# A change to a kernel

A Trainium2 kernel in Tile for eight cores. Each change is traced through the code before it is run; then its result is given, and at the end why.

## The inputs

From the reference program:

~~~python
kernel_name = 'mk_adj_resnorm_d4_adj_r2_817e0f'
~~~

The reference program's inputs, by name, type and shape, before any split over the cores:

~~~text
x: bfloat16 [2048, 256]
adj: bfloat16 [2048, 2048]
L0_gnn_W: bfloat16 [4, 64, 64]
L0_gnn_V: bfloat16 [4, 2, 64, 1]
L0_gnn_enc_bn_gamma: bfloat16 [256]
L0_gnn_enc_bn_beta: bfloat16 [256]
L0_gnn_enc_mlp_W: bfloat16 [256, 256]
L0_gnn_enc_mlp_b: bfloat16 [256]
L0_gnn_enc_mlp_bn_gamma: bfloat16 [256]
L0_gnn_enc_mlp_bn_beta: bfloat16 [256]
L0_gnn_dec_mlp_W: bfloat16 [256, 256]
L0_gnn_dec_mlp_b: bfloat16 [256]
L0_gnn_dec_mlp_bn_gamma: bfloat16 [256]
L0_gnn_dec_mlp_bn_beta: bfloat16 [256]
L1_gnn_W: bfloat16 [256, 256]
L2_gnn_Wq: bfloat16 [256, 256]
L2_gnn_bq: bfloat16 [256]
L2_gnn_Wk: bfloat16 [256, 256]
L2_gnn_bk: bfloat16 [256]
L2_gnn_Wv: bfloat16 [256, 256]
L2_gnn_bv: bfloat16 [256]
L3_gnn_W: bfloat16 [256, 256]
L3_gnn_b: bfloat16 [256]
~~~

## The kernel

This version passes the check below.

~~~python
import concourse.bass as bass
from concourse import mybir
from concourse.masks import make_identity
CORES = ("core_a", "core_b", "hbm")
AF = mybir.ActivationFunctionType
OP = mybir.AluOpType
AX = mybir.AxisListType
BF = mybir.dt.bfloat16
F32 = mybir.dt.float32
I32 = mybir.dt.int32
ET = mybir.EngineType
EPS_BN = 1e-6
EPS_LN = 1e-5
EPS_DEG = 1e-8
def input_shard_spec():
    return {"x": (CORES, None), "adj": (CORES, None)}
def kernel(tc, ins, outs):
    nc = tc.nc
    groups = [list(range(8))]
    out = outs[0]
    with tc.sbuf_pool(name="sb", bufs=1) as sb:
        def tile(shape, dt, name, tag=None, bufs=1):
            return sb.tile(shape, dt, name=name, tag=tag or name, bufs=bufs)
        recv = {}
        half = ([128, 8, 256], BF)
        for name, (shape, dt) in dict(
            f2=([128, 8, 256], BF), xw=([128, 8, 2, 4, 66], BF), st1=([128, 8, 12], F32),
            st2=([128, 8, 12], F32), h0=half, h1=half, st3=([128, 8, 12], F32), x10=half, x11=half,
            x2t0=half, x2t1=half, v=([128, 8, 2, 256], BF), x30=half, x31=half, o0=half, o1=half,
        ).items():
            recv[name] = tile(shape, dt, "g_" + name)
        names = list(recv)
        with tc.collective(replica_groups=groups, shared_outs=[t[120:128] if n == "f2" else t[:] for n, t in recv.items()], sems=len(names)) as cc:
            def gather(name, src, pattern="R p f -> S p R f", dst=None):
                sem = cc.sems[names.index(name)]
                dst = recv[name][:] if dst is None else dst
                inc = cc.remote_dma_broadcast_einops(dst, src, remote_sem=sem, repeat=pattern)
                cc.wait_inc(sem, inc, acquire=[dst])
                return recv[name]
            with tc.manual_schedule(engines={ET.PE, ET.DVE, ET.Activation}):
                body(tc, nc, sb, tile, ins, out, gather, recv)
def body(tc, nc, sb, tile, ins, out, gather, recv):
    V, S, PE, G = nc.vector, nc.scalar, nc.tensor, nc.gpsimd
    def ts(out, in0, s1, op0, s2=None, op1=None):
        if op1 is None:
            V.tensor_scalar(out=out, in0=in0, scalar1=s1, scalar2=None, op0=op0)
        else:
            V.tensor_scalar(out=out, in0=in0, scalar1=s1, scalar2=s2, op0=op0, op1=op1)
    def tt(out, a, b, op, eng=None):
        (eng or V).tensor_tensor(out=out, in0=a, in1=b, op=op)
    def stt(out, a, s, b, op0, op1):
        V.scalar_tensor_tensor(out=out, in0=a, scalar=s, in1=b, op0=op0, op1=op1)
    wl = tile([128, 2, 64], BF, "wl")
    nc.scalar.dma_start(out=wl[:], in_=ins["L0_gnn_W"][:, :, :].rearrange("(c h) d e -> (h d) c e", h=2))
    vb = tile([128, 2, 2, 64], BF, "vb")
    for hh, eng in enumerate((nc.sync, nc.scalar)):
        eng.dma_start(out=vb[hh * 64:(hh + 1) * 64].rearrange("p c k e -> p c (k e)"),
                      in_=ins["L0_gnn_V"][:, :, :, :].rearrange("(c t) k d o -> t c (k d o)", t=2)[hh:hh + 1].to_broadcast([64, 2, 128]))
    x = tile([128, 2, 256], BF, "x")
    nc.sync.dma_start(out=x[:], in_=ins["x"][:, :].rearrange("(c p) f -> p c f", p=128))
    adj = tile([128, 2, 2048], BF, "adj")
    for q in range(2):
        nc.sync.dma_start(out=adj[:, :, q * 1024:(q + 1) * 1024], in_=ins["adj"][:, q * 1024:(q + 1) * 1024].rearrange("(c p) j -> p c j", p=128))
    wnames = ["L0_gnn_enc_mlp_W", "L0_gnn_dec_mlp_W", "L1_gnn_W", "L2_gnn_Wq", "L2_gnn_Wk", "L2_gnn_Wv", "L3_gnn_W"]
    vec_names = ["L0_gnn_enc_bn_gamma", "L0_gnn_enc_bn_beta", "L0_gnn_enc_mlp_b", "L0_gnn_enc_mlp_bn_gamma",
                 "L0_gnn_enc_mlp_bn_beta", "L0_gnn_dec_mlp_b", "L0_gnn_dec_mlp_bn_gamma", "L0_gnn_dec_mlp_bn_beta",
                 "L2_gnn_bq"]
    nv = len(vec_names)
    wall = tile([128, len(wnames), 2, 256], BF, "wall")
    wload = {n: wall[:, k] for k, n in enumerate(wnames)}
    vecs = tile([16, 256], BF, "vecs")
    rows = tile([1, 2, 256], BF, "rows")
    ones = tile([128, 128], BF, "ones")
    V.memset(ones[:], 1.0)
    warm = tile([128, 2], F32, "warm")
    S.activation(warm[:], ones[:, 0:2], AF.Sigmoid)
    ident = tile([128, 128], BF, "ident")
    make_identity(nc, ident[:])
    f2g = recv["f2"]
    G.memset(f2g[0:96], 0.0)
    G.memset(f2g[96:120], 0.0)
    wv = tile([128, 2, 3, 128], BF, "wv")
    V.memset(wv[:], 0.0)
    bd = tile([128, 2, 128], BF, "bd")
    V.memset(bd[:], 0.0)
    xwo = tile([128, 2, 4, 66], BF, "xwo")
    V.memset(xwo[:, :, :, 64:66], 1.0)
    identf = tile([128, 8], F32, "identf")
    V.tensor_copy(identf[:], ident[:, 120:128])
    onecol = tile([128, 1], F32, "onecol")
    V.tensor_reduce(out=onecol[:], in_=identf[:, 4:8], axis=AX.X, op=OP.add)
    ident2 = tile([128, 128], BF, "ident2")
    ts(ident2[:], ident[:], 2.0, OP.mult)
    with tc.psum_pool(name="psA", bufs=1) as ps:
        def ptile(shape, dt, tag, bufs):
            return ps.tile(shape, dt, name=tag, tag=tag, bufs=bufs)
        def small(shape, dt):
            return ptile(shape, dt, "small", 2)
        px = small([128, 2, 2, 128], BF)
        for fc in range(2):
            for c in range(2):
                PE.transpose(px[:, fc, c, :], x[:, c, fc * 128:(fc + 1) * 128], ident[:])
        xt = tile([128, 2, 256], BF, "xt")
        S.copy(xt[:], px[:].rearrange("p a b c -> p a (b c)"))
        wvm = tile([128, 2, 2, 64], F32, "wvm")
        wvr = tile([128, 2, 2], F32, "wvr")
        tt(wvm[:], vb[:], wl[:].unsqueeze(2).to_broadcast([128, 2, 2, 64]), OP.mult)
        V.tensor_reduce(out=wvr[:], in_=wvm[:], axis=AX.X, op=OP.add)
        wvf = wv[:].rearrange("p a k b -> p (a k b)")
        for hh in range(2):
            rws = slice(hh * 64, (hh + 1) * 64)
            o = 120 + hh
            V.tensor_copy(wvf[rws, o:o + 387:386], wvr[rws, :, 1])
        for hh in range(2):
            rws = slice(hh * 64, (hh + 1) * 64)
            o = (1 + hh) * 128 + 124 + hh
            V.tensor_copy(wvf[rws, o:o + 387:386], wvr[rws, :, 0])
        p = small([128, 256], F32)
        for c in range(2):
            PE.matmul(p[:], lhsT=wv[:, c, 0, :], rhs=xt[:, c, :], start=(c == 0), stop=(c == 1))
        f2 = tile([128, 256], BF, "f2")
        ts(f2[:], p[:], onecol[:, 0:1], OP.add)
        gather("f2", f2[120:128], dst=f2g[120:128])
        f1 = tile([128, 4, 256], BF, "f1", "f1")
        for c in range(2):
            p = small([128, 2, 256], F32)
            for hh in range(2):
                PE.matmul(p[:, hh, :], lhsT=wv[:, c, 1 + hh, :], rhs=xt[:, c, :], start=True, stop=True)
            if c == 0:
                tt(f1[:, 0:2, :], p[:], identf[:, 0:2].unsqueeze(2).to_broadcast([128, 2, 256]), OP.add)
            else:
                for hh in range(2):
                    S.activation(f1[:, 2 + hh, :], p[:, hh, :], AF.Identity, bias=identf[:, 2 + hh:3 + hh])
        for hh in range(2):
            rws = slice(hh * 64, (hh + 1) * 64)
            V.tensor_copy(bd[rws, :, hh * 64:(hh + 1) * 64], wl[rws, :, :])
        p = small([128, 2, 2, 128], F32)
        for c in range(2):
            for fc in range(2):
                PE.matmul(p[:, c, fc, :], lhsT=xt[:, fc, c * 128:(c + 1) * 128], rhs=bd[:, fc, :], start=True, stop=True)
        S.copy(xwo[:, :, :, 0:64], p[:].rearrange("p c f (h d) -> p c (f h) d", d=64))
        xwg = gather("xw", xwo[:], pattern="R p c h d -> S p R c h d")
        V.memset(wall[:, :, 0, 0:1], 0.0)
        for n in wnames[:2]:
            nc.sync.dma_start(out=wload[n], in_=ins[n][:, :].rearrange("(c p) f -> p c f", p=128))
        for k, n in enumerate(vec_names):
            nc.sync.dma_start(out=vecs[k:k + 1, :], in_=ins[n][:].unsqueeze(0))
        for n in wnames[2:]:
            nc.sync.dma_start(out=wload[n], in_=ins[n][:, :].rearrange("(c p) f -> p c f", p=128))
        for k, n in enumerate(("L2_gnn_bv", "L3_gnn_b")):
            nc.sync.dma_start(out=rows[:, k, :], in_=ins[n][:].unsqueeze(0))
        adjt = tile([128, 16, 256], BF, "adjt")
        def adj_transpose(q, c, copy):
            p = small([128, 4, 128], BF)
            for k in range(4):
                jc = 4 * q + k
                PE.transpose(p[:, k, :], adj[:, c, jc * 128:(jc + 1) * 128], ident[:])
            copy(adjt[:, 4 * q:4 * q + 4, c * 128:(c + 1) * 128], p[:])
        et = [tile([128, 16, 256], BF, "et%d" % h) for h in range(4)]
        nm01 = tile([128, 16, 256], BF, "nm01")
        dg = [tile([128, 2, 128], BF, "dg%d" % h) for h in range(4)]
        nmax = tile([128, 4, 2], BF, "nmax")
        wrow = tile([128, 4, 2], BF, "wrow")
        mxs, zs = {}, {}
        def z_group(g):
            h, q = divmod(g, 4)
            z = ptile([128, 4, 256], F32, "z", 2)
            for k in range(4):
                jc = 4 * q + k
                PE.matmul(z[:, k, :], lhsT=f2g[:, jc // 2, (jc % 2) * 128:(jc % 2 + 1) * 128], rhs=f1[:, h, :], start=True, stop=True)
            S.activation(et[h][:, 4 * q:4 * q + 4, :], z[:], AF.Sigmoid)
        def prod(h, q, eng=None):
            sl = slice(4 * q, 4 * q + 4)
            tt(et[h][:, sl, :], et[h][:, sl, :], adjt[:, sl, :], OP.mult, eng)
        def tree(h, n, eng=None):
            if n == 8:
                mx = mxs[h] = tile([128, 8, 256], BF, "mx%d" % h, "mx", 2)
                tt(mx[:], et[h][:, 0:8, :], et[h][:, 8:16, :], OP.max, eng)
            else:
                mx = mxs[h]
                tt(mx[:, 0:n, :], mx[:, 0:n, :], mx[:, n:2 * n, :], OP.max, eng)
        pmx = {}
        def max_transpose(h):
            p = pmx[h] = small([128, 2, 128], BF)
            for c in range(2):
                PE.transpose(p[:, c, :], mxs[h][:, 0, c * 128:(c + 1) * 128], ident[:])
        def max_diag(h):
            nm = tile([128, 2], F32, "nm%d" % h)
            V.tensor_reduce(out=nm[:], in_=pmx[h][:], axis=AX.X, op=OP.max, negate=True)
            ts(nmax[:, h, :], nm[:], 0.0, OP.min)
            for c in range(2):
                ts(dg[h][:, c, :], ident[:], nmax[:, h, c:c + 1], OP.mult)
        mbs = {}
        def max_bcast(h):
            p = small([128, 256], F32)
            PE.matmul(p[:], lhsT=ones[:], rhs=dg[h][:].rearrange("p c i -> p (c i)"), start=True, stop=True)
            mb = mbs[h] = tile([128, 256], BF, "mb%d" % h)
            V.tensor_copy(mb[:], p[:])
        def sub(h, q):
            sl = slice(4 * q, 4 * q + 4)
            tt(et[h][:, sl, :], et[h][:, sl, :], mbs[h][:].unsqueeze(1).to_broadcast([128, 4, 256]), OP.add)
        def exp_sb(h, q):
            S.activation(et[h][:, 8 * q:8 * q + 8, :], et[h][:, 8 * q:8 * q + 8, :], AF.Exp)
        def exp_ps(h, q):
            db = dg[h][:].rearrange("p c i -> p (c i)").unsqueeze(1).to_broadcast([128, 2, 256])
            z = ptile([128, 4, 256], F32, "z", 2)
            for k in range(2):
                jc = 4 * q + 2 * k
                PE.matmul(z[:, 2 * k:2 * k + 2, :], lhsT=ident[:], rhs=et[h][:, jc:jc + 2, :], start=True, stop=False)
                PE.matmul(z[:, 2 * k:2 * k + 2, :], lhsT=ones[:], rhs=db, start=False, stop=True)
            S.activation(et[h][:, 4 * q:4 * q + 4, :], z[:], AF.Exp)
        acc, nmx = [], []
        def nonedge(c, qs):
            if 0 in qs:
                nmx.append(ptile([128, 4, 66], F32, "acc", 2))
            for jc in qs:
                PE.matmul(nmx[c][:], lhsT=nm01[:, jc, c * 128:(c + 1) * 128],
                          rhs=xwg[:, jc // 2, jc % 2, :, :].rearrange("p h d -> p (h d)"), start=(jc == 0), stop=(jc == 15))
        def att(h, c):
            if len(acc) <= c:
                acc.append(ptile([128, 4, 66], F32, "acc", 2))
            for jc in range(16):
                PE.matmul(acc[c][:, h, 0:65], lhsT=et[h][:, jc, c * 128:(c + 1) * 128],
                          rhs=xwg[:, jc // 2, jc % 2, h, 0:65], start=(jc == 0), stop=(jc == 15))
        nmxs = tile([128, 2, 4, 66], F32, "nmxs")
        araw = tile([128, 2, 4, 66], F32, "araw")
        def correct(h):
            for c in range(2):
                stt(araw[:, c, h, 0:65], nmxs[:, c, h, 0:65], wrow[:, h, c:c + 1], acc[c][:, h, 0:65], OP.mult, OP.subtract)
        r = tile([128, 2, 4], F32, "r")
        flag = tile([128, 2], F32, "flag")
        xa = tile([128, 2, 4, 64], BF, "xa")
        def finish(h0, h1):
            ts(r[:, :, h0:h1], araw[:, :, h0:h1, 64], -0.5, OP.min)
            V.reciprocal(r[:, :, h0:h1], r[:, :, h0:h1])
            for c in range(2):
                tt(xa[:, c, h0:h1], araw[:, c, h0:h1, 0:64], r[:, c, h0:h1].unsqueeze(2).to_broadcast([128, h1 - h0, 64]), OP.mult)
        def edge_only(h, q, eng=None):
            sl = slice(4 * q, 4 * q + 4)
            tt(et[h][:, sl, :], et[h][:, sl, :], nm01[:, sl, :], OP.mult, eng)
        adj_transpose(0, 0, V.tensor_copy)
        adj_transpose(0, 1, V.tensor_copy)
        z_group(0)
        z_group(1)
        for q in range(1, 4):
            for c in range(2):
                adj_transpose(q, c, V.tensor_copy)
            z_group(q + 1)
        for q in range(4):
            prod(0, q)
        ts(nm01[:], adjt[:], 0.0, OP.is_equal)
        for g in range(5, 10):
            z_group(g)
        tree(0, 8)
        prod(1, 0)
        tree(0, 4)
        tree(0, 2)
        prod(1, 1)
        tree(0, 1)
        for q in range(4):
            nonedge(0, range(4 * q, 4 * q + 4))
            z_group(10 + q)
        max_transpose(0)
        max_diag(0)
        prod(1, 2)
        prod(1, 3)
        z_group(14)
        max_bcast(0)
        z_group(15)
        tree(1, 8)
        for q in range(4):
            prod(2, q, G)
        sub(0, 0)
        tree(1, 4)
        sub(0, 1)
        tree(1, 2)
        V.tensor_copy(nmxs[:, 0], nmx[0][:])
        tree(1, 1)
        nonedge(1, range(0, 16))
        max_transpose(1)
        max_diag(1)
        sub(0, 2)
        sub(0, 3)
        V.tensor_copy(nmxs[:, 1], nmx[1][:])
        for q in range(2):
            exp_sb(0, q)
        exp_ps(1, 0)
        exp_ps(1, 1)
        prod(3, 2, G)
        prod(3, 3, G)
        prod(3, 0)
        prod(3, 1)
        tree(3, 8)
        tree(3, 4)
        tree(3, 2)
        tree(3, 1)
        for c in range(2):
            att(0, c)
        exp_ps(1, 2)
        exp_ps(1, 3)
        max_transpose(3)
        max_diag(3)
        tree(2, 8)
        tree(2, 4)
        tree(2, 2)
        tree(2, 1)
        S.activation(wrow[:, 0:2, :], nmax[:, 0:2, :], AF.Exp)
        exp_ps(3, 0)
        exp_ps(3, 1)
        for c in range(2):
            att(1, c)
        exp_ps(3, 2)
        exp_ps(3, 3)
        max_transpose(2)
        max_diag(2)
        max_bcast(2)
        for q in range(4):
            sub(2, q)
        ts(nm01[:], nm01[:], 0.0, OP.is_equal)
        S.activation(wrow[:, 2:4, :], nmax[:, 2:4, :], AF.Exp)
        for q in range(2):
            exp_sb(2, q)
        for q in range(4):
            edge_only(0, q, G)
        correct(0)
        correct(1)
        finish(0, 2)
        for c in range(2):
            att(3, c)
        pd = small([128, 2], F32)
        for c in range(2):
            for jc in range(16):
                PE.matmul(pd[:, c:c + 1], lhsT=adjt[:, jc, c * 128:(c + 1) * 128], rhs=ones[:, 0:1], start=(jc == 0), stop=(jc == 15))
        dd = tile([128, 4], F32, "dd")
        ts(dd[:, 0:2], pd[:], 1.0, OP.add)
        ts(dd[:, 2:4], pd[:], EPS_DEG, OP.add)
        for c in range(2):
            att(2, c)
        correct(3)
        correct(2)
        finish(2, 4)
    with tc.psum_pool(name="psB", bufs=1, reuse_waits="tile") as ps:
        def small(shape, dt):
            return ps.tile(shape, dt, name="small", tag="small", bufs=4)
        def big(shape, dt):
            return ps.tile(shape, dt, name="big", tag="big", bufs=2)
        def wtile(shape, dt):
            return ps.tile(shape, dt, name="wt", tag="wt", bufs=1)
        hp = ps.tile([128, 512], F32, name="heat", tag="heat", bufs=1)
        def heat(n, gate=None):
            if gate is not None:
                PE.matmul(hp[0:1, 0:8], lhsT=gate.bitcast(BF)[:, 1:2], rhs=adj[:, 0, 0:8], start=True, stop=True)
            for k in range(n):
                PE.matmul(hp[:], lhsT=ident[:], rhs=adj[:, k % 2, 0:512], start=True, stop=True)
        def transposed(n):
            wt = tile([128, 2, 256], BF, "t_" + n)
            p = wtile([128, 2, 2, 128], BF)
            for a in range(2):
                for b in range(2):
                    PE.transpose(p[:, b, a, :], wload[n][:, a, b * 128:(b + 1) * 128], ident[:])
            S.copy(wt[:], p[:].rearrange("p a b c -> p a (b c)"))
            return wt
        def to_cols(src):
            res = []
            for fc in range(2):
                p = small([128, 2, 128], BF)
                for c in range(2):
                    PE.transpose(p[:, c, :], src[:, c, fc * 128:(fc + 1) * 128], ident[:])
                res.append(p[:].rearrange("p a b -> p (a b)"))
            return res
        def rsqrt_steps(out, var, eps, fold, name):
            n = out.shape[1]
            t = tile([128, 6, n], F32, name + "_rs")
            v, y, f, u, q = (t[:, k, :] for k in range(5))
            return [
                lambda: ts(v, var, eps, OP.add) if isinstance(eps, float) else tt(v, var, eps, OP.add),
                lambda: ts(y.bitcast(I32), v.bitcast(I32), -0.5, OP.mult, float(0x5F1FFFF9), OP.add),
                lambda: tt(u, y, y, OP.mult),
                lambda: ts(f, y, -0.6941095198745708, OP.mult) if fold is None else stt(f, y, -0.6941095198745708, fold, OP.mult, OP.mult),
                lambda: tt(u, u, v, OP.mult),
                lambda: stt(q, u, -3.346113, u, OP.add, OP.mult),
                lambda: stt(q, q, 4.440480, u, OP.add, OP.mult),
                lambda: stt(out, q, -3.533617, f, OP.add, OP.mult),
            ]
        def rsqrt(out, var, eps, fold, name):
            for step in rsqrt_steps(out, var, eps, fold, name):
                step()
        p = wtile([128, 2, 16], BF)
        for c in range(2):
            PE.transpose(p[:, c, 0:nv], vecs[0:nv, c * 128:(c + 1) * 128], ident[0:nv, 0:nv])
        vt = tile([128, 2, 16], F32, "vt")
        S.copy(vt[:, :, 0:nv], p[:, :, 0:nv])
        def vec(n):
            return vt[:, :, vec_names.index(n)]
        def bn_send(tag, srcs):
            st = tile([128, 2, 6], F32, "st_" + tag)
            for c in range(2):
                V.bn_stats(st[:, c, :], srcs[c])
            return gather(tag, st[:].rearrange("p a b -> p (a b)"))
        def bn_coef(tag, g, gamma, beta):
            mv = tile([128, 2, 2], F32, "mv_" + tag)
            sc = tile([128, 2], F32, "s_" + tag)
            nmean = tile([128, 2], F32, "nmean_" + tag)
            gv = g[:].rearrange("p r (c k) -> p c r k", c=2)
            for c in range(2):
                V.bn_aggr(mv[:, c, :], gv[:, c])
            heat(4, mv[:, 1, 1:2])
            steps = rsqrt_steps(sc[:], mv[:, :, 1], EPS_BN, vec(gamma), "bn_" + tag)
            for step in steps[:2]:
                step()
            ts(nmean[:], mv[:, :, 0], -1.0, OP.mult)
            for step in steps[2:]:
                step()
            t = tile([128, 2], F32, "t_" + tag)
            for c in range(2):
                stt(t[:, c:c + 1], nmean[:, c:c + 1], sc[:, c:c + 1], vec(beta)[:, c:c + 1], OP.mult, OP.add)
            return [sc[:, c:c + 1] for c in range(2)], [t[:, c:c + 1] for c in range(2)]
        def affine(dst, src, s, t):
            ts(dst[:, 0, :], src[0], s[0], OP.mult, t[0], OP.add)
            S.activation(dst[:, 1, :], src[1], AF.Identity, bias=t[1], scale=s[1])
        def linear_t(w, src, add=None):
            res = []
            for ec in range(2):
                p = small([128, 256], F32)
                if add is not None:
                    PE.matmul(p[:], lhsT=ident[:], rhs=add[:, ec, :], start=True, stop=False)
                for k in range(2):
                    PE.matmul(p[:], lhsT=w[:, k, ec * 128:(ec + 1) * 128], rhs=src[:, k, :], start=(add is None and k == 0), stop=(k == 1))
                res.append(p)
            return res
        def elu(dst, u, full, b, name):
            m = tile([128, 2, 256], F32, name + "_m", "elu_m", 1)
            e = tile([128, 2, 256], F32, name + "_e", "elu_e", 1)
            d = tile([128, 2, 256], F32, name + "_d", "elu_d", 1)
            if b is None:
                ts(m[:, 0], u[0][:], 0.0, OP.min)
                S.activation(m[:, 1], u[1][:], AF.Relu, scale=-1.0)
                bm = [-1.0, -1.0]
            else:
                ts(m[:, 0], u[0][:], b[0][:, 0:1], OP.add, 0.0, OP.min)
                S.activation(m[:, 1], u[1][:], AF.Relu, bias=b[2][:, 1:2], scale=-1.0)
                bm = [b[1][:, c:c + 1] for c in range(2)]
            heat(3, m[:, 0, 0:1])
            S.activation(e[:, 0], m[:, 0], AF.Exp)
            S.activation(e[:, 1], m[:, 1], AF.Exp, scale=-1.0)
            stt(d[:, 0], full[0][:], bm[0], m[:, 0], OP.add, OP.subtract)
            stt(d[:, 1], full[1][:], bm[1], m[:, 1], OP.add, OP.add)
            for c in range(2):
                tt(dst[:, c], d[:, c], e[:, c], OP.add)
        def bias_cols(n):
            t = tile([128, 2, 2], F32, "b_" + n)
            ts(t[:, 0, :], vec(n), -1.0, OP.add)
            ts(t[:, 1, :], vec(n), -1.0, OP.mult)
            return vec(n), t[:, 0, :], t[:, 1, :]
        xct = to_cols(xa[:].rearrange("p c h d -> p c (h d)"))
        g1 = bn_send("st1", xct)
        wenct = transposed("L0_gnn_enc_mlp_W")
        wdect = transposed("L0_gnn_dec_mlp_W")
        wqt = transposed("L2_gnn_Wq")
        wkt = transposed("L2_gnn_Wk")
        heat(2)
        for q in range(4):
            edge_only(2, q, G)
        ddi = tile([128, 4], F32, "ddi")
        steps = rsqrt_steps(ddi[:], dd[:], 0.0, None, "deg")
        for k in range(2):
            edge_only(1, k)
            for step in steps[4 * k:4 * k + 4]:
                step()
        s1, t1 = bn_coef("st1", g1, "L0_gnn_enc_bn_gamma", "L0_gnn_enc_bn_beta")
        xnt = tile([128, 2, 256], BF, "xnt")
        affine(xnt, xct, s1, t1)
        benc = bias_cols("L0_gnn_enc_mlp_b")
        bdec = bias_cols("L0_gnn_dec_mlp_b")
        u = linear_t(wenct, xnt)
        full = linear_t(wenct, xnt, xnt)
        for q in range(2, 4):
            edge_only(1, q)
        ht = tile([128, 2, 256], BF, "ht")
        elu(ht, u, full, benc, "elu1")
        hr = tile([128, 2, 256], BF, "hr")
        hg = []
        for c in range(2):
            p = small([128, 2, 128], BF)
            for fc in range(2):
                PE.transpose(p[:, fc, :], ht[:, fc, c * 128:(c + 1) * 128], ident[:])
            (V.tensor_copy if c else S.copy)(hr[:, c, :], p[:].rearrange("p a b -> p (a b)"))
            hg.append(gather("h%d" % c, hr[:, c, :]))
            if c == 0:
                g2 = bn_send("st2", [ht[:, c, :] for c in range(2)])
        for q in range(4):
            edge_only(3, q)
        w3t = transposed("L3_gnn_W")
        heat(3)
        p = wtile([128, 2, 128], BF)
        for c in range(2):
            PE.transpose(p[:, c, :], bd[:, c, :], ident[:])
        bdt = tile([128, 2, 128], BF, "bdt")
        S.copy(bdt[:], p[:])
        ts(flag[:], araw[:, :, 0, 64], -0.5, OP.is_lt)
        rp = tile([128, 2, 4], F32, "rp")
        stt(rp[:], r[:], -1.0, flag[:].unsqueeze(2).to_broadcast([128, 2, 4]), OP.mult, OP.mult)
        dfl = tile([128, 2, 128], BF, "dfl")
        for c in range(2):
            ts(dfl[:, c, :], ident[:], flag[:, c:c + 1], OP.mult)
        pf = wtile([128, 256], F32)
        PE.matmul(pf[:], lhsT=ones[:], rhs=dfl[:].rearrange("p c i -> p (c i)"), start=True, stop=True)
        s2, t2 = bn_coef("st2", g2, "L0_gnn_enc_mlp_bn_gamma", "L0_gnn_enc_mlp_bn_beta")
        t2f = tile([128, 2, 256], F32, "t2f", "f1")
        for c in range(2):
            ts(t2f[:, c, :], pf[:], t2[c], OP.mult)
        di = [ddi[:, k:k + 1] for k in range(4)]
        dsq = tile([128, 4], F32, "dsq")
        tt(dsq[:], dd[:], ddi[:], OP.mult)
        edd = tile([128, 4], F32, "edd")
        ts(edd[:], dd[:], EPS_LN, OP.mult)
        yr = tile([128, 2, 4, 64], BF, "yr")
        ac = [big([128, 4, 64], F32) for c in range(2)]
        for cj in range(2):
            for c in range(2):
                for h in range(4):
                    for rk in range(8):
                        PE.matmul(ac[c][:, h, :], lhsT=et[h][:, 2 * rk + cj, c * 128:(c + 1) * 128],
                                  rhs=hg[cj][:, rk, h * 64:(h + 1) * 64], start=(cj == 0 and rk == 0 and h == 0), stop=(cj == 1 and rk == 7),
                                  skip_group_check=True)
        for c in range(2):
            tt(yr[:, c], ac[c][:], rp[:, c, :].unsqueeze(2).to_broadcast([128, 4, 64]), OP.mult)
        p = to_cols(yr[:].rearrange("p c h d -> p c (h d)"))
        yt = tile([128, 2, 256], BF, "yt")
        u = []
        for c in range(2):
            stt(yt[:, c, :], p[c], s2[c], t2f[:, c, :], OP.mult, OP.add)
            u.append(small([128, 256], F32))
            PE.matmul(u[c][:], lhsT=bdt[:, c, :], rhs=yt[:, c, :], start=True, stop=True)
        yct = tile([128, 2, 256], BF, "yct")
        elu(yct, u, u, None, "elu2")
        u = linear_t(wdect, yct)
        full = linear_t(wdect, yct, yct)
        gt = tile([128, 2, 256], F32, "gt")
        elu(gt, u, full, bdec, "elu3")
        g3 = bn_send("st3", [gt[:, c, :] for c in range(2)])
        heat(3)
        s3, t3 = bn_coef("st3", g3, "L0_gnn_dec_mlp_bn_gamma", "L0_gnn_dec_mlp_bn_beta")
        zt = tile([128, 2, 256], BF, "zt")
        affine(zt, [gt[:, c, :] for c in range(2)], s3, t3)
        pre = []
        for c in range(2):
            p = big([128, 256], F32)
            PE.matmul(p[:], lhsT=ident[:], rhs=x[:, c, :], start=True, stop=False, skip_group_check=True)
            pre.append(p)
        for fc in range(2):
            for c in range(2):
                PE.matmul(pre[c][:, fc * 128:(fc + 1) * 128], lhsT=zt[:, fc, c * 128:(c + 1) * 128], rhs=ident[:],
                          start=False, stop=(fc == 1), skip_group_check=True)
        def ln_stats(pre, eps, fold, name, heat=heat):
            mv = tile([128, 2, 2], F32, name + "_mv")
            st = tile([128, 2, 6], F32, name + "_st")
            y = tile([128, 2], F32, name + "_y")
            for c in range(2):
                V.bn_stats(st[:, c, :], pre[c])
            for c in range(2):
                V.bn_aggr(mv[:, c, :], st[:, c, :])
            if name in ("ln1", "ln2", "ln3"):
                heat(4, mv[:, 1, 1:2])
            rsqrt(y[:], mv[:, :, 1], eps, fold, name)
            return [mv[:, c, 0:1] for c in range(2)], y
        def normalize(dst, pre, m, y):
            ts(dst, pre, m, OP.subtract, y, OP.mult)
        m, y = ln_stats([p[:] for p in pre], EPS_LN, ddi[:, 0:2], "ln1")
        x1s = tile([128, 2, 256], BF, "x1s")
        x1g = []
        for c in range(2):
            normalize(x1s[:, c, :], pre[c][:], m[c], y[:, c:c + 1])
            x1g.append(gather("x1%d" % c, x1s[:, c, :]))
        x1q = tile([128, 2, 256], F32, "x1q")
        yq = tile([128, 2], F32, "ln1_yq")
        tt(yq[:], y[:], dd[:, 0:2], OP.mult)
        for c in range(2):
            normalize(x1q[:, c, :], pre[c][:], m[c], yq[:, c:c + 1])
        p = wtile([128, 2, 256], F32)
        for dc in range(2):
            for ec in range(2):
                PE.matmul(p[:, dc, :], lhsT=wqt[:, ec, dc * 128:(dc + 1) * 128], rhs=wkt[:, ec, :], start=(ec == 0), stop=(ec == 1))
        mqk = tile([128, 2, 256], BF, "mqk")
        S.mul(mqk[:], p[:], 1.0 / 16.0)
        bqb = tile([128, 2], BF, "bqb")
        S.copy(bqb[:], vec("L2_gnn_bq"))
        p = wtile([128, 2], F32)
        for kc in range(2):
            for ec in range(2):
                PE.matmul(p[:, kc:kc + 1], lhsT=wkt[:, ec, kc * 128:(kc + 1) * 128], rhs=bqb[:, ec:ec + 1], start=(ec == 0), stop=(ec == 1))
        gb = tile([128, 2], F32, "gb")
        S.mul(gb[:], p[:], 1.0 / 16.0)
        p = wtile([128, 256], F32)
        PE.matmul(p[:], lhsT=ones[0:1, :], rhs=rows[:, 1, :], start=True, stop=True)
        b3b = tile([128, 256], F32, "b3b")
        S.copy(b3b[:], p[:])
        heat(3)
        def adj_times(g, own, name):
            p = [big([128, 256], F32) for fc in range(2)]
            if own is not None:
                for c in range(2):
                    for fc in range(2):
                        PE.matmul(p[fc][:, c * 128:(c + 1) * 128], lhsT=own[:, c, fc * 128:(fc + 1) * 128], rhs=ident[:],
                                  start=(c == 0), stop=False, skip_group_check=True)
            for c in range(2):
                for fc in range(2):
                    for rk in range(8):
                        PE.matmul(p[fc][:], lhsT=g[c][:, rk, fc * 128:(fc + 1) * 128], rhs=adjt[:, 2 * rk + c, :],
                                  start=(own is None and c == 0 and rk == 0), stop=(c == 1 and rk == 7), skip_group_check=True)
            yt = tile([128, 2, 256], BF, name)
            V.tensor_copy(yt[:, 0, :], p[0][:])
            S.copy(yt[:, 1, :], p[1][:])
            return yt
        def linear_r(src, w, add=()):
            ps_ = [small([128, 256], F32) for c in range(2)]
            for c in range(2):
                for k, a in enumerate(add):
                    PE.matmul(ps_[c][:], lhsT=ident[:], rhs=a[:, c, :], start=(k == 0), stop=False)
            for fc in range(2):
                for c in range(2):
                    PE.matmul(ps_[c][:], lhsT=src[:, fc, c * 128:(c + 1) * 128], rhs=w[:, fc, :], start=(fc == 0 and not add), stop=(fc == 1))
            return ps_
        y1t = adj_times(x1g, x1s, "y1t")
        p = linear_r(y1t, wload["L1_gnn_W"])
        pre = tile([128, 2, 256], F32, "pre2")
        for c in range(2):
            stt(pre[:, c, :], p[c][:], 0.0, x1q[:, c, :], OP.max, OP.add)
        m, y = ln_stats([pre[:, c, :] for c in range(2)], edd[:, 0:2], None, "ln2")
        x2b = tile([128, 2, 256], BF, "x2b")
        x2t = tile([128, 2, 2, 128], BF, "x2t")
        x2tg = []
        for c in range(2):
            normalize(x2b[:, c, :], pre[:, c, :], m[c], y[:, c:c + 1])
            p = small([128, 2, 128], BF)
            for fc in range(2):
                PE.transpose(p[:, fc, :], x2b[:, c, fc * 128:(fc + 1) * 128], ident[:])
            (V.tensor_copy if c else S.copy)(x2t[:, c], p[:])
            x2tg.append(gather("x2t%d" % c, x2t[:, c].rearrange("p a b -> p (a b)")))
        x2 = tile([128, 2, 256], F32, "x2", "gt")
        p = small([128, 2, 256], F32)
        for kc in range(2):
            for c in range(2):
                for k in range(2):
                    PE.matmul(p[:, kc, c * 128:(c + 1) * 128], lhsT=mqk[:, k, kc * 128:(kc + 1) * 128], rhs=x2t[:, c, k, :], start=(k == 0), stop=(k == 1))
        gtt = tile([128, 2, 256], BF, "gtt")
        for c in range(2):
            ts(gtt[:, c, :], p[:, c, :], gb[:, c:c + 1], OP.add)
        p = small([128, 2, 256], F32)
        for c in range(2):
            for fc in range(2):
                PE.matmul(p[:, c, :], lhsT=x2t[:, c, fc, :], rhs=wload["L2_gnn_Wv"][:, fc, :], start=(fc == 0), stop=False)
            PE.matmul(p[:, c, :], lhsT=ones[0:1, :], rhs=rows[:, 0, :], start=False, stop=True)
        vo = tile([128, 2, 256], BF, "vo")
        S.copy(vo[:], p[:])
        vg = gather("v", vo[:], pattern="R p c f -> S p R c f")
        for c in range(2):
            normalize(x2[:, c, :], pre[:, c, :], m[c], y[:, c:c + 1])
    with tc.psum_pool(name="psC", bufs=1, reuse_waits="tile") as ps:
        pt = tile([128, 16, 2, 128], BF, "pt")
        rs = tile([128, 2], F32, "rs")
        pre = tile([128, 2, 256], F32, "pre3", "x1q")
        sps, nms = {}, {}
        prs = [tile([128, 2048], BF, "pr%d" % c, "mx", 2) for c in range(2)]
        rqs = [tile([128, 4], F32, "rq%d" % c) for c in range(2)]
        mqs = [tile([128, 4], F32, "mq%d" % c) for c in range(2)]
        def score(c, q):
            cj, r4 = divmod(q, 2)
            p = sps[c, q] = ps.tile([128, 512], F32, name="s", tag="s", bufs=5)
            av = adj[:, c, :].rearrange("p (r j i) -> p r j i", j=2, i=128)[:, 4 * r4:4 * r4 + 4, cj, :]
            PE.matmul(p[:], lhsT=ident2[:], rhs=av, start=True, stop=False)
            for kc in range(2):
                kv = x2tg[cj][:].rearrange("p r (k i) -> p r k i", k=2)[:, 4 * r4:4 * r4 + 4, kc, :]
                PE.matmul(p[:], lhsT=gtt[:, kc, c * 128:(c + 1) * 128], rhs=kv, start=False, stop=(kc == 1))
            V.tensor_reduce(out=mqs[c][:, q:q + 1], in_=p[:], axis=AX.X, op=OP.max)
        def row_max(c):
            nms[c] = tile([128, 1], F32, "l2nm%d" % c)
            V.tensor_reduce(out=nms[c][:], in_=mqs[c][:], axis=AX.X, op=OP.max, negate=True)
        tps = {}
        def soft(c, q):
            S.activation(prs[c][:, q * 512:(q + 1) * 512], sps[c, q][:], AF.Exp, bias=nms[c][:, 0:1], accum_out=rqs[c][:, q:q + 1])
        def flip(c, q):
            p = ps.tile([128, 4, 128], BF, name="tp", tag="tp", bufs=2)
            for k in range(4):
                PE.transpose(p[:, k, :], prs[c][:, (4 * q + k) * 128:(4 * q + k + 1) * 128], ident[:])
            V.tensor_copy(pt[:, 4 * q:4 * q + 4, c, :], p[:])
        def attend(c):
            V.tensor_reduce(out=rs[:, c:c + 1], in_=rqs[c][:], axis=AX.X, op=OP.add)
            V.reciprocal(rs[:, c:c + 1], rs[:, c:c + 1])
            p = ps.tile([128, 256], F32, name="o", tag="o", bufs=1)
            for k in range(16):
                cj, rk = divmod(k, 8)
                PE.matmul(p[:], lhsT=pt[:, k, c, :], rhs=vg[:, rk, cj, :], start=(k == 0), stop=(k == 15))
            stt(pre[:, c, :], p[:], rs[:, c:c + 1], x2[:, c, :], OP.mult, OP.add)
        for q in range(4):
            score(0, q)
        row_max(0)
        score(1, 0)
        for q in range(4):
            soft(0, q)
            if q:
                score(1, q)
            flip(0, q)
        row_max(1)
        attend(0)
        for q in range(4):
            soft(1, q)
            flip(1, q)
        attend(1)
    with tc.psum_pool(name="psD", bufs=1, reuse_waits="tile") as ps:
        def small(shape, dt):
            return ps.tile(shape, dt, name="small", tag="small", bufs=3)
        def big(shape, dt):
            return ps.tile(shape, dt, name="big", tag="big", bufs=2)
        hp = ps.tile([128, 512], F32, name="heat", tag="heat", bufs=1)
        def heat(n, gate=None):
            if gate is not None:
                PE.matmul(hp[0:1, 0:8], lhsT=gate.bitcast(BF)[:, 1:2], rhs=adj[:, 0, 0:8], start=True, stop=True)
            for k in range(n):
                PE.matmul(hp[:], lhsT=ident[:], rhs=adj[:, k % 2, 0:512], start=True, stop=True)
        m, y = ln_stats([pre[:, c, :] for c in range(2)], EPS_LN, ddi[:, 2:4], "ln3", heat)
        x3s = tile([128, 2, 256], BF, "x3s")
        x3g = []
        for c in range(2):
            normalize(x3s[:, c, :], pre[:, c, :], m[c], y[:, c:c + 1])
            x3g.append(gather("x3%d" % c, x3s[:, c, :]))
        x3q = tile([128, 2, 256], F32, "x3q", "pre2")
        x3h = tile([128, 2, 256], BF, "x3h")
        x3l = tile([128, 2, 256], BF, "x3l")
        yq = tile([128, 2], F32, "ln3_yq")
        tt(yq[:], y[:], dd[:, 2:4], OP.mult)
        for c in range(2):
            normalize(x3q[:, c, :], pre[:, c, :], m[c], yq[:, c:c + 1])
            stt(x3q[:, c, :], b3b[:], dsq[:, 2 + c:3 + c], x3q[:, c, :], OP.mult, OP.add)
            V.tensor_copy(x3h[:, c, :], x3q[:, c, :])
            tt(x3l[:, c, :], x3q[:, c, :], x3h[:, c, :], OP.subtract)
        heat(4, x3q[:, 0, 0:1])
        y3t = adj_times(x3g, None, "y3t")
        p = linear_r(y3t, w3t, (x3h, x3l))
        m, y = ln_stats([p[c][:] for c in range(2)], edd[:, 2:4], None, "ln4")
        x4 = tile([128, 2, 256], BF, "x4")
        ov = out[:, :].rearrange("(r c p) f -> p c r f", p=128, c=2)
        for c in range(2):
            normalize(x4[:, c, :], p[c][:], m[c], y[:, c:c + 1])
            og = gather("o%d" % c, x4[:, c, :])
            nc.sync.dma_start(out=ov[:, c], in_=og[:])
~~~

## The check

Each version is built for the chip and then run in the instruction-level simulator with its race detector on. The run must end, and the outputs must be finite and agree with the reference within bounds. A version can fail by a data race, a semaphore race, a deadlock, NaN or inf, wrong values, a read of memory that it has not written, or a refusal by the build. The simulator fills memory that was never written with NaN and refuses most reads of bytes that still belong to an earlier tile. Tile gives a tile its slot at its first write; tiles of one tag take their slots in the order in which the code first writes them, while other ready work may be reordered; a deadlock over slots is found when the kernel is built.

## Change 1, to the kernel above

~~~diff
--- before.py
+++ after.py
@@ -72,6 +72,8 @@
     rows = tile([1, 2, 256], BF, "rows")
     ones = tile([128, 128], BF, "ones")
     V.memset(ones[:], 1.0)
+    wv = tile([128, 2, 3, 128], BF, "wv")
+    V.memset(wv[:], 0.0)
     warm = tile([128, 2], F32, "warm")
     S.activation(warm[:], ones[:, 0:2], AF.Sigmoid)
     ident = tile([128, 128], BF, "ident")
@@ -79,8 +81,6 @@
     f2g = recv["f2"]
     G.memset(f2g[0:96], 0.0)
     G.memset(f2g[96:120], 0.0)
-    wv = tile([128, 2, 3, 128], BF, "wv")
-    V.memset(wv[:], 0.0)
     bd = tile([128, 2, 128], BF, "bd")
     V.memset(bd[:], 0.0)
     xwo = tile([128, 2, 4, 66], BF, "xwo")
@@ -96,12 +96,18 @@
             return ps.tile(shape, dt, name=tag, tag=tag, bufs=bufs)
         def small(shape, dt):
             return ptile(shape, dt, "small", 2)
+        hz = ptile([128, 4, 256], F32, "z", 2)
+        def preheat(n):
+            for k in range(n):
+                PE.matmul(hz[:, 0:2, :], lhsT=ones[:], rhs=ones[:].unsqueeze(1).to_broadcast([128, 4, 128]), start=True, stop=True)
+        preheat(6)
         px = small([128, 2, 2, 128], BF)
         for fc in range(2):
             for c in range(2):
                 PE.transpose(px[:, fc, c, :], x[:, c, fc * 128:(fc + 1) * 128], ident[:])
         xt = tile([128, 2, 256], BF, "xt")
         S.copy(xt[:], px[:].rearrange("p a b c -> p a (b c)"))
+        preheat(2)
         wvm = tile([128, 2, 2, 64], F32, "wvm")
         wvr = tile([128, 2, 2], F32, "wvr")
         tt(wvm[:], vb[:], wl[:].unsqueeze(2).to_broadcast([128, 2, 2, 64]), OP.mult)
@@ -187,15 +193,17 @@
         def max_diag(h):
             nm = tile([128, 2], F32, "nm%d" % h)
             V.tensor_reduce(out=nm[:], in_=pmx[h][:], axis=AX.X, op=OP.max, negate=True)
+            for c in range(2):
+                ts(dg[h][:, c, :], ident[:], nm[:, c:c + 1], OP.mult, 0.0, OP.min)
             ts(nmax[:, h, :], nm[:], 0.0, OP.min)
-            for c in range(2):
-                ts(dg[h][:, c, :], ident[:], nmax[:, h, c:c + 1], OP.mult)
         mbs = {}
-        def max_bcast(h):
-            p = small([128, 256], F32)
-            PE.matmul(p[:], lhsT=ones[:], rhs=dg[h][:].rearrange("p c i -> p (c i)"), start=True, stop=True)
-            mb = mbs[h] = tile([128, 256], BF, "mb%d" % h)
-            V.tensor_copy(mb[:], p[:])
+        def max_bcast_mm(h):
+            mbs[h] = small([128, 256], F32)
+            PE.matmul(mbs[h][:], lhsT=ones[:], rhs=dg[h][:].rearrange("p c i -> p (c i)"), start=True, stop=True)
+        def max_bcast_copy(h):
+            mb = tile([128, 256], BF, "mb%d" % h)
+            V.tensor_copy(mb[:], mbs[h][:])
+            mbs[h] = mb
         def sub(h, q):
             sl = slice(4 * q, 4 * q + 4)
             tt(et[h][:, sl, :], et[h][:, sl, :], mbs[h][:].unsqueeze(1).to_broadcast([128, 4, 256]), OP.add)
@@ -216,12 +224,14 @@
             for jc in qs:
                 PE.matmul(nmx[c][:], lhsT=nm01[:, jc, c * 128:(c + 1) * 128],
                           rhs=xwg[:, jc // 2, jc % 2, :, :].rearrange("p h d -> p (h d)"), start=(jc == 0), stop=(jc == 15))
-        def att(h, c):
-            if len(acc) <= c:
-                acc.append(ptile([128, 4, 66], F32, "acc", 2))
-            for jc in range(16):
-                PE.matmul(acc[c][:, h, 0:65], lhsT=et[h][:, jc, c * 128:(c + 1) * 128],
-                          rhs=xwg[:, jc // 2, jc % 2, h, 0:65], start=(jc == 0), stop=(jc == 15))
+        def att(h, qs=range(4)):
+            for q in qs:
+                for c in range(2):
+                    if len(acc) <= c:
+                        acc.append(ptile([128, 4, 66], F32, "acc", 2))
+                    for jc in range(4 * q, 4 * q + 4):
+                        PE.matmul(acc[c][:, h, 0:65], lhsT=et[h][:, jc, c * 128:(c + 1) * 128],
+                                  rhs=xwg[:, jc // 2, jc % 2, h, 0:65], start=(jc == 0), stop=(jc == 15))
         nmxs = tile([128, 2, 4, 66], F32, "nmxs")
         araw = tile([128, 2, 4, 66], F32, "araw")
         def correct(h):
@@ -238,95 +248,76 @@
         def edge_only(h, q, eng=None):
             sl = slice(4 * q, 4 * q + 4)
             tt(et[h][:, sl, :], et[h][:, sl, :], nm01[:, sl, :], OP.mult, eng)
-        adj_transpose(0, 0, V.tensor_copy)
-        adj_transpose(0, 1, V.tensor_copy)
         z_group(0)
         z_group(1)
+        for q in range(4):
+            for c in range(2):
+                adj_transpose(q, c, V.tensor_copy)
+            if q % 2:
+                z_group(2 + q // 2)
+        prod(0, 0, G)
         for q in range(1, 4):
-            for c in range(2):
-                adj_transpose(q, c, V.tensor_copy)
-            z_group(q + 1)
-        for q in range(4):
             prod(0, q)
         ts(nm01[:], adjt[:], 0.0, OP.is_equal)
-        for g in range(5, 10):
+        for g in range(4, 10):
             z_group(g)
+            if g in (4, 5):
+                prod(1, g - 4, G)
         tree(0, 8)
-        prod(1, 0)
+        prod(1, 2)
         tree(0, 4)
         tree(0, 2)
-        prod(1, 1)
+        prod(1, 3)
         tree(0, 1)
-        for q in range(4):
-            nonedge(0, range(4 * q, 4 * q + 4))
-            z_group(10 + q)
+        nonedge(0, range(0, 4))
+        z_group(10)
         max_transpose(0)
         max_diag(0)
-        prod(1, 2)
-        prod(1, 3)
-        z_group(14)
-        max_bcast(0)
-        z_group(15)
+        nonedge(0, range(4, 8))
+        z_group(11)
+        nonedge(0, range(8, 12))
+        z_group(12)
+        max_bcast_mm(0)
         tree(1, 8)
-        for q in range(4):
-            prod(2, q, G)
+        max_bcast_copy(0)
+        nonedge(0, range(12, 16))
+        z_group(13)
         sub(0, 0)
         tree(1, 4)
         sub(0, 1)
         tree(1, 2)
         V.tensor_copy(nmxs[:, 0], nmx[0][:])
         tree(1, 1)
-        nonedge(1, range(0, 16))
+        z_group(14)
         max_transpose(1)
         max_diag(1)
+        z_group(15)
         sub(0, 2)
         sub(0, 3)
+        for q in range(4):
+            prod(2, q, G)
+        for q in range(3):
+            prod(3, q, G)
+        nonedge(1, range(0, 16))
         V.tensor_copy(nmxs[:, 1], nmx[1][:])
         for q in range(2):
             exp_sb(0, q)
         exp_ps(1, 0)
         exp_ps(1, 1)
-        prod(3, 2, G)
-        prod(3, 3, G)
-        prod(3, 0)
-        prod(3, 1)
-        tree(3, 8)
-        tree(3, 4)
-        tree(3, 2)
-        tree(3, 1)
-        for c in range(2):
-            att(0, c)
+        tree(2, 8)
+        tree(2, 4)
+        prod(3, 3)
+        tree(2, 2)
+        tree(2, 1)
+        max_transpose(2)
+        max_diag(2)
+        att(0)
+        max_bcast_mm(2)
+        max_bcast_copy(2)
         exp_ps(1, 2)
         exp_ps(1, 3)
-        max_transpose(3)
-        max_diag(3)
-        tree(2, 8)
-        tree(2, 4)
-        tree(2, 2)
-        tree(2, 1)
-        S.activation(wrow[:, 0:2, :], nmax[:, 0:2, :], AF.Exp)
-        exp_ps(3, 0)
-        exp_ps(3, 1)
-        for c in range(2):
-            att(1, c)
-        exp_ps(3, 2)
-        exp_ps(3, 3)
-        max_transpose(2)
-        max_diag(2)
-        max_bcast(2)
         for q in range(4):
             sub(2, q)
-        ts(nm01[:], nm01[:], 0.0, OP.is_equal)
-        S.activation(wrow[:, 2:4, :], nmax[:, 2:4, :], AF.Exp)
-        for q in range(2):
-            exp_sb(2, q)
-        for q in range(4):
-            edge_only(0, q, G)
-        correct(0)
-        correct(1)
-        finish(0, 2)
-        for c in range(2):
-            att(3, c)
         pd = small([128, 2], F32)
         for c in range(2):
             for jc in range(16):
@@ -334,10 +325,33 @@
         dd = tile([128, 4], F32, "dd")
         ts(dd[:, 0:2], pd[:], 1.0, OP.add)
         ts(dd[:, 2:4], pd[:], EPS_DEG, OP.add)
-        for c in range(2):
-            att(2, c)
+        S.activation(wrow[:, 0:2, :], nmax[:, 0:2, :], AF.Exp)
+        for q in range(2):
+            exp_sb(2, q)
+        tree(3, 8)
+        tree(3, 4)
+        ts(nm01[:], nm01[:], 0.0, OP.is_equal)
+        tree(3, 2)
+        tree(3, 1)
+        att(1)
+        max_transpose(3)
+        max_diag(3)
+        exp_ps(3, 0)
+        exp_ps(3, 1)
+        for q in range(4):
+            edge_only(0, q, G)
+        S.activation(wrow[:, 2:4, :], nmax[:, 2:4, :], AF.Exp)
+        correct(0)
+        correct(1)
+        finish(0, 2)
+        exp_ps(3, 2)
+        exp_ps(3, 3)
+        att(2)
+        for q in range(4):
+            edge_only(2, q, G)
+        correct(2)
+        att(3)
         correct(3)
-        correct(2)
         finish(2, 4)
     with tc.psum_pool(name="psB", bufs=1, reuse_waits="tile") as ps:
         def small(shape, dt):
@@ -354,7 +368,7 @@
                 PE.matmul(hp[:], lhsT=ident[:], rhs=adj[:, k % 2, 0:512], start=True, stop=True)
         def transposed(n):
             wt = tile([128, 2, 256], BF, "t_" + n)
-            p = wtile([128, 2, 2, 128], BF)
+            p = big([128, 2, 2, 128], BF)
             for a in range(2):
                 for b in range(2):
                     PE.transpose(p[:, b, a, :], wload[n][:, a, b * 128:(b + 1) * 128], ident[:])
@@ -404,7 +418,6 @@
             gv = g[:].rearrange("p r (c k) -> p c r k", c=2)
             for c in range(2):
                 V.bn_aggr(mv[:, c, :], gv[:, c])
-            heat(4, mv[:, 1, 1:2])
             steps = rsqrt_steps(sc[:], mv[:, :, 1], EPS_BN, vec(gamma), "bn_" + tag)
             for step in steps[:2]:
                 step()
@@ -440,7 +453,7 @@
                 ts(m[:, 0], u[0][:], b[0][:, 0:1], OP.add, 0.0, OP.min)
                 S.activation(m[:, 1], u[1][:], AF.Relu, bias=b[2][:, 1:2], scale=-1.0)
                 bm = [b[1][:, c:c + 1] for c in range(2)]
-            heat(3, m[:, 0, 0:1])
+            heat(4)
             S.activation(e[:, 0], m[:, 0], AF.Exp)
             S.activation(e[:, 1], m[:, 1], AF.Exp, scale=-1.0)
             stt(d[:, 0], full[0][:], bm[0], m[:, 0], OP.add, OP.subtract)
@@ -455,18 +468,19 @@
         xct = to_cols(xa[:].rearrange("p c h d -> p c (h d)"))
         g1 = bn_send("st1", xct)
         wenct = transposed("L0_gnn_enc_mlp_W")
+        heat(1)
         wdect = transposed("L0_gnn_dec_mlp_W")
+        heat(1)
         wqt = transposed("L2_gnn_Wq")
+        heat(1)
         wkt = transposed("L2_gnn_Wk")
-        heat(2)
-        for q in range(4):
-            edge_only(2, q, G)
+        heat(1)
         ddi = tile([128, 4], F32, "ddi")
         steps = rsqrt_steps(ddi[:], dd[:], 0.0, None, "deg")
-        for k in range(2):
-            edge_only(1, k)
-            for step in steps[4 * k:4 * k + 4]:
-                step()
+        for k in range(8):
+            steps[k]()
+            if k == 1:
+                edge_only(1, 0)
         s1, t1 = bn_coef("st1", g1, "L0_gnn_enc_bn_gamma", "L0_gnn_enc_bn_beta")
         xnt = tile([128, 2, 256], BF, "xnt")
         affine(xnt, xct, s1, t1)
@@ -474,7 +488,7 @@
         bdec = bias_cols("L0_gnn_dec_mlp_b")
         u = linear_t(wenct, xnt)
         full = linear_t(wenct, xnt, xnt)
-        for q in range(2, 4):
+        for q in range(1, 3):
             edge_only(1, q)
         ht = tile([128, 2, 256], BF, "ht")
         elu(ht, u, full, benc, "elu1")
@@ -488,6 +502,7 @@
             hg.append(gather("h%d" % c, hr[:, c, :]))
             if c == 0:
                 g2 = bn_send("st2", [ht[:, c, :] for c in range(2)])
+        edge_only(1, 3)
         for q in range(4):
             edge_only(3, q)
         w3t = transposed("L3_gnn_W")
@@ -539,7 +554,7 @@
         gt = tile([128, 2, 256], F32, "gt")
         elu(gt, u, full, bdec, "elu3")
         g3 = bn_send("st3", [gt[:, c, :] for c in range(2)])
-        heat(3)
+        heat(8)
         s3, t3 = bn_coef("st3", g3, "L0_gnn_dec_mlp_bn_gamma", "L0_gnn_dec_mlp_bn_beta")
         zt = tile([128, 2, 256], BF, "zt")
         affine(zt, [gt[:, c, :] for c in range(2)], s3, t3)
@@ -560,8 +575,7 @@
                 V.bn_stats(st[:, c, :], pre[c])
             for c in range(2):
                 V.bn_aggr(mv[:, c, :], st[:, c, :])
-            if name in ("ln1", "ln2", "ln3"):
-                heat(4, mv[:, 1, 1:2])
+            heat(dict(ln1=5, ln2=6, ln3=10, ln4=0)[name])
             rsqrt(y[:], mv[:, :, 1], eps, fold, name)
             return [mv[:, c, 0:1] for c in range(2)], y
         def normalize(dst, pre, m, y):
@@ -734,7 +748,6 @@
             stt(x3q[:, c, :], b3b[:], dsq[:, 2 + c:3 + c], x3q[:, c, :], OP.mult, OP.add)
             V.tensor_copy(x3h[:, c, :], x3q[:, c, :])
             tt(x3l[:, c, :], x3q[:, c, :], x3h[:, c, :], OP.subtract)
-        heat(4, x3q[:, 0, 0:1])
         y3t = adj_times(x3g, None, "y3t")
         p = linear_r(y3t, w3t, (x3h, x3l))
         m, y = ln_stats([p[c][:] for c in range(2)], edd[:, 2:4], None, "ln4")
~~~

### Trace

1. The hunks in order.
- `wv` and its memset move ahead of `warm`; same tile and shape.
- New `hz`, tag `z`, [128,4,256] F32, with `preheat(6)` and `preheat(2)` on PE.
- `max_diag` builds `dg[h]` from F32 `nm` with mult then min, and writes `nmax` afterwards.
- `max_bcast` splits into `max_bcast_mm` (PE, tag `small`) and `max_bcast_copy` (DVE).
- `att(h, qs)` loops q outside, c inside, over `acc[0]` and `acc[1]`.
- The main psA sequence is reordered: z groups, products (more on Pool), trees, exps, `pd`, corrections. Tags `small`, `z`, `acc`, `mx`.
- `transposed` takes `big` instead of `wt`.
- Gated `heat` calls go or become ungated, in `bn_coef`, `elu`, `ln_stats`, after `st3` and before `y3t`.
- `edge_only` calls for heads 0, 1 and 2 move.

2. Is `preheat` legal? The output `hz[:, 0:2, :]` is 2*256*4 = 2048 bytes, one bank; the rhs is `ones[:].unsqueeze(1).to_broadcast([128, 4, 128])`, 512 columns. The Trainium skill's PSUM page limits one matmul output to one bank, and this fills exactly one. Element counts agree although the dims are grouped differently; `score` likewise puts a [4,128] view into `[128, 512]`. `ones` was written by `V.memset(ones[:], 1.0)`. Nobody reads `hz`. Closed.

3. Does `hz` upset PSUM slots? psA holds `z` 2*2 banks, `small` 2, `acc` 2: eight banks, unchanged since `hz` joins tag `z`. First writes: `hz` takes slot 0, `z_group(0)` slot 1, `z_group(1)` slot 0 again. The last access to `hz` is `preheat(2)`, earlier on PE than any z group, so the release has no dependence on later work.

4. Does the new `dg` equal the old? On the diagonal it is min(1*nm, 0); elsewhere min(0*nm, 0) is a zero. The old form rounded min(nm,0) to BF in `nmax` and multiplied by 1. The new form rounds the same value on output. `nm` is a [128,1] F32 pointer and 0.0 an immediate, legal for one tensor_scalar. `wrow` still reads `nmax`, now written second. Same numbers.

5. The name `mbs[h]` first holds a PSUM tile, then the SBUF tile. Does any `sub` see the PSUM one? `max_bcast_copy(0)` precedes `sub(0, 0)`, and `max_bcast_copy(2)` precedes `sub(2, q)`. Heads 1 and 3 use `exp_ps` and read `dg`. Between mm(0) and copy(0) no other `small` tile is made: `tree(1, 8)` is SBUF only. The following `small` is pmx[1], which takes pmx[0]'s slot, freed by `max_diag(0)`. Closed.

6. Are all z groups and products present, after their producers? z groups: 0, 1, then at q=1 group 2, at q=3 group 3, then 4..9, then 10, 11, 12, 13, 14, 15: sixteen, none twice. Head 0: prod 0 on Pool, 1..3 on DVE, after groups 0..3 and all eight transposes. Head 1: prod(1,0) follows group 4, prod(1,1) group 5, and 2 and 3 come after group 9. Head 2's four and head 3's first three follow group 15; prod(3,3) is on DVE before `tree(3, 8)`. Pool operands are SBUF BF tiles `et`, `adjt`, `nm01`, so the rule that GpSimd cannot touch PSUM holds.

7. Are the max trees safe on tag `mx`, two slots? The first-write order is now mx0, mx1, mx2, mx3. mx2 needs mx0 released, by `max_transpose(0)` earlier on PE; mx3 needs `max_transpose(1)`, also earlier than `tree(3, 8)`. Later pr0 and pr1 need transposes 2 and 3, both in psA. `tree(h,8)` reads raw products before any in-place shift: `sub(0,0)` follows `tree(0,8)`, `exp_ps(1,0)` follows `tree(1,8)`, `sub(2)` follows `tree(2,8)`, `exp_ps(3,0)` follows `tree(3,8)`.

8. Does the new `att` break accumulation? For h=0: q=0, c=0 runs jc 0..3 with start at jc=0 into `acc[0]`; q=0, c=1 does the same in `acc[1]`; q=1 continues jc 4..7 with start False; q=3 stops at 15. By the Trainium skill's PSUM page, a start clears the written bits of its whole bank. `acc[0]` and `acc[1]` are separate tiles in separate banks, so the interleaved groups do not clear each other. Within one bank the heads go 0, 1, 2, 3, each finished before the next start; completed data is not cleared, only bits. Columns 0:65 are written and 0:65 are read. Closed.

9. Do `acc` slots turn over? nmx[0] and nmx[1] fill both; their readers are `V.tensor_copy(nmxs[:, 0], ...)` and `nmxs[:, 1]`, the second emitted after `nonedge(1, range(0, 16))` and before `att(0)`. The first copy comes after `nonedge(0, range(12, 16))`. `nm01` is inverted only after `nonedge(1)`, and every `edge_only` follows the inversion.

10. Is there a cycle among PE, DVE and ACT, which keep code order? PE: `max_transpose(2)` waits `tree(2,1)` on DVE; DVE ahead of that waits the `nonedge(1)` matmuls, earlier on PE, and Pool products, which wait only on sigmoids and `adjt`. PE `max_bcast_mm(2)` follows `att(0)`, which waits `exp_sb(0)`, fed by `sub(0,3)`. ACT's `exp_sb(2)` waits `sub(2)`; DVE's `sub(2)` precedes the `dd` ops that wait on `pd`. PE then does `att(1)`, fed by `exp_ps(1,3)`, ahead of `exp_sb(2)` on ACT. `max_transpose(3)` waits `tree(3,1)`; `wrow[2:4]` on ACT waits `max_diag(3)`, while PE's `exp_ps(3,2)` waits only for ACT's `exp_ps(3,0)`, which is ahead of `wrow`. `correct(0)` waits `att(1)`, earlier on PE. Every edge points backward; no cycle.

11. Are the corrections fed and the PSUM banks kept apart? `wrow[0:2]` and both `att` precede `correct(0)` and `correct(1)`; `wrow[2:4]` precedes `correct(2)` and `correct(3)`. `att(2)` writes the same `acc` tiles after DVE reads, `att(3)` after `correct(2)`; these are same-tile dependencies, serialized per bank. `finish(0, 2)` and `finish(2, 4)` both have their `araw` heads.

12. Is each `edge_only` done once and after its `att`? Head 0: four on Pool after `att(0)`. Head 2: four after `att(2)`. Head 1: 0 inside the step loop, 1 and 2 by `range(1, 3)`, 3 after `g2`. Head 3: four afterwards. All stand before the `ac` matmuls. The step loop runs k=0..7, all eight deg steps.

13. psB's `big`: a [128,2,2,128] BF tile is 1024 bytes, one bank; small 4 + big 2 + wt 1 + heat 1 = 8 banks. The third `transposed` waits for the first's `S.copy`, earlier on ACT. `w3t` likewise precedes `ac`.

14. `heat(dict(ln1=5, ln2=6, ln3=10, ln4=0)[name])`: all four names exist; ln4 calls with n=0 and no gate, so nothing is emitted through the default argument. ln3 passes the psD `heat`. Ungated heats read `ident` and `adj`, long loaded, and write only `hp`, which no output reads. The removed gates carried no wait that another instruction used.

15. Weighing: no fault survived. The riskiest new access is the q-interleaved `att`, with two open groups; it closes on `acc.append(ptile([128, 4, 66], F32, "acc", 2))`, which gives each c its own bank. The slot order around `max_bcast_mm` comes next and closes by code order. The forecast is a pass.

Verdict before the run: it passes the check (chance of passing: 90 in 100).

### Result

The version passed the check.

## Why change 1 passed

A near version read memory that it had not written, or went out of bounds:

~~~text
concourse.bass_interp.WorkerFailure: Worker process crashed during simulation: 1 (exit code 1), 2 (exit code 1), 3 (exit code 1), 4 (exit code 1), 5 (exit code 1), 6 (exit code 1), 7 (exit code 1), 8 (exit code 1)
Worker 1 raised RuntimeError: Attempt to read data for sbuf tensor et1_229 (id: 45) accessed memory that's uninitialized
(The other workers' errors are in this exception's `raised`, and on stderr.)
~~~

From that version to this one:

~~~diff
--- before.py
+++ after.py
@@ -260,8 +260,8 @@
             prod(0, q)
         ts(nm01[:], adjt[:], 0.0, OP.is_equal)
-        for q in range(2):
-            prod(1, q, G)
         for g in range(4, 10):
             z_group(g)
+            if g in (4, 5):
+                prod(1, g - 4, G)
         tree(0, 8)
         prod(1, 2)
@@ -281,8 +281,4 @@
         tree(1, 8)
         max_bcast_copy(0)
-        for q in range(4):
-            prod(2, q, G)
-        for q in range(3):
-            prod(3, q, G)
         nonedge(0, range(12, 16))
         z_group(13)
@@ -299,4 +295,8 @@
         sub(0, 2)
         sub(0, 3)
+        for q in range(4):
+            prod(2, q, G)
+        for q in range(3):
+            prod(3, q, G)
         nonedge(1, range(0, 16))
         V.tensor_copy(nmxs[:, 1], nmx[1][:])
@@ -347,7 +347,7 @@
         exp_ps(3, 2)
         exp_ps(3, 3)
+        att(2)
         for q in range(4):
             edge_only(2, q, G)
-        att(2)
         correct(2)
         att(3)
~~~

The easiest place to break is where Pool products stand among the z groups. `prod` multiplies `et[h]` in place, so it reads what `z_group` wrote through `S.activation(et[h][:, 4 * q:4 * q + 4, :], z[:], AF.Sigmoid)`. Group g fills head g // 4, quarter g % 4, so groups 4 and 5 fill the first two quarters of `et1`.

The near version put `prod(1, q, G)` for q 0 and 1 before `for g in range(4, 10)`, so the product was traced before any write of `et1`. Its message, a read of uninitialized `et1_229`, fits that. In a Tile program a read is tied to the writes traced before it; a later sigmoid is no producer for it. That rule follows from Tile's dependency tracking and the message.

Here `if g in (4, 5): prod(1, g - 4, G)` follows `z_group(g)`, and the products of heads 2 and 3 follow `z_group(15)`. In the near version they stood before `z_group(13)`, which fills a quarter of `et3` that `prod(3, 1, G)` reads; that would be a second such read (not run past the first).

The near version also had `edge_only(2, q, G)` before `att(2)`, which would feed masked values to a sum that `correct(2)` expects unmasked (not run). Here `att(2)` comes first.

On a chip. No chip run of this version is shown, and a pass in the simulator leaves that open.

The trace in hindsight. The forecast was right. Step 6 decided it: it pairs each product with the z groups before it, the very order the near version broke. Step 12 covers the other moved line, "Head 2: four after `att(2)`".

Step 10 holds one loose claim: "`wrow[2:4]` on ACT waits `max_diag(3)`, while PE's `exp_ps(3,2)` waits only for ACT's `exp_ps(3,0)`". `exp_ps(3, 2)` also reads `dg[3]` from `max_diag(3)` and the third quarter of `et[3]`, which `prod(3, 2, G)` wrote on Pool; those edges point backward too, so its conclusion stands. Step 1 has a slip as well: it lists the `heat` call after `st3` among the gated ones, but that call never had a gate, and only its count changes, from `heat(3)` to `heat(8)`. Nothing later rests on it.

The run settles the build: no slot deadlock among `z`, `small`, `acc` and `mx`, and no refusal of the broadcast `preheat` operand.

To carry over. When in-place products move to another engine or earlier in a reordered schedule, map each to the group that first writes its slice, and check that this write is traced before it and that every unmasked read precedes the mask.
